# A change to a kernel

A Trainium2 kernel in Tile. Each change is traced through the code before it is run; then its result is given, and at the end why.

## The inputs

The reference program's inputs, by name, type and shape:

~~~text
L0_attn_x: float32 [2, 2048, 512]
L0_attn_Wq: float32 [512, 2048]
L0_attn_Wk: float32 [512, 2048]
L0_attn_Wv: float32 [512, 2048]
L0_attn_Wa: float32 [512, 16]
L0_attn_ba: float32 [16]
L0_attn_Wb: float32 [512, 16]
L0_attn_bb: float32 [16]
L0_attn_Wg: float32 [512, 2048]
L0_attn_Wo: float32 [2048, 512]
L0_attn_qcw: float32 [2048, 4]
L0_attn_qcb: float32 [2048]
L0_attn_kcw: float32 [2048, 4]
L0_attn_kcb: float32 [2048]
L0_attn_vcw: float32 [2048, 4]
L0_attn_vcb: float32 [2048]
L0_attn_ln_w: float32 [128]
L0_attn_ln_b: float32 [128]
L0_ffn_topk_idx: int32 [2, 256, 4]
L0_ffn_topk_weight: float32 [2, 256, 4]
L0_ffn_gate_weight: float32 [16, 352, 512]
L0_ffn_up_weight: float32 [16, 352, 512]
L0_ffn_down_weight: float32 [16, 512, 352]
~~~

## The kernel

This version passes the check below.

~~~python
from contextlib import ExitStack
import concourse.bass as bass
import concourse.tile as tile
from concourse import mybir
from concourse._compat import with_exitstack
F32 = mybir.dt.float32
I32 = mybir.dt.int32
AF = mybir.ActivationFunctionType
ALU = mybir.AluOpType
PSUM = bass.MemoryType.PSUM
DRAM = bass.MemoryType.DRAM
P = 128
NB, T, HID = 2, 2048, 512
H, D, KS = 16, 128, 4
C = 128
NC = T // C
BLK = 512
NBK = T // BLK
CB = BLK // C
NKT = HID // P
HG = 2
NP = H // HG
NHC = HG * NC
Q = 32
NQ = C // Q
NE, FI, TOPK, NFT = 16, 352, 4, 512
FT = [(0, 128), (128, 128), (256, 96)]
FC = NFT // P
NT = NFT * TOPK // P + NE - 1
EW = 2 * NKT * FI + len(FT) * HID
EPS = 1e-5
DW = C + 1
K_ID, K_LE, K_LT, K_GT, K_ONE, K_NEG, K_COL, K_ROW = range(8)
N_CONST = 8
@with_exitstack
def block_kernel(ctx, tc, x, wq, wk, wv, wg, wo, wa, wb, ba, bb, par, consts,
                 topk_idx, topk_w, ew, out):
    nc = tc.nc
    cp = ctx.enter_context(tc.tile_pool(name="const", bufs=1))
    dp = ctx.enter_context(tc.tile_pool(name="spill", bufs=1, space=DRAM))
    ps_p = ctx.enter_context(tc.tile_pool(name="ps_p", bufs=2, space=PSUM))
    ps_l = ctx.enter_context(tc.tile_pool(name="ps_l", bufs=3, space=PSUM))
    ps_c = ctx.enter_context(tc.tile_pool(name="ps_c", bufs=2, space=PSUM))
    ps_o = ctx.enter_context(tc.tile_pool(name="ps_o", bufs=1, space=PSUM))
    def bank(pool, tag):
        return pool.tile([P, 512], F32, tag=tag, name=tag)
    cst = cp.tile([P, N_CONST, P], F32)
    nc.sync.dma_start(out=cst, in_=consts.rearrange("p (n j) -> p n j", j=P))
    ident = cst[:, K_ID, :]
    def over(m, *dims):
        a = cst[:, m, :]
        return bass.AP(a.tensor, a.offset, [a.ap[0], *[(0, d) for d in dims], a.ap[1]])
    prm = cp.tile([P, 3 * H * (KS + 1) + 2], F32)
    nc.sync.dma_start(out=prm, in_=par)
    def tap(p, h, j):
        o = (p * H + h) * KS + j
        return prm[:, o:o + 1]
    def cbias(p, h):
        o = 3 * H * KS + p * H + h
        return prm[:, o:o + 1]
    lnh = cp.tile([P, 2], F32)
    nc.vector.tensor_scalar(lnh, prm[:, 3 * H * (KS + 1):], 0.5, None, ALU.mult)
    mhalf = cp.tile([P, 4], F32)
    nc.vector.memset(mhalf, -0.5)
    keep = cp.tile([P, 2], F32)
    nc.vector.memset(keep, 0.0)
    for i in range(NQ):
        nc.vector.memset(keep[i * Q:(i + 1) * Q, i % 2:i % 2 + 1], 1.0)
    gtot = [cp.tile([P, NC, H], F32, tag=f"gtot{b}", name=f"gtot{b}") for b in range(NB)]
    gd0 = [cp.tile([P, NC, H], F32, tag=f"gd0{b}", name=f"gd0{b}") for b in range(NB)]
    gd1 = [cp.tile([P, NC, H], F32, tag=f"gd1{b}", name=f"gd1{b}") for b in range(NB)]
    lbc = [cp.tile([P, NC, H], F32, tag=f"lbc{b}", name=f"lbc{b}") for b in range(NB)]
    tw = cp.tile([P, FC * TOPK], F32)
    pos = cp.tile([P, FC * TOPK], I32)
    halo = [[cp.tile([P, KS - 1], F32, tag=f"halo{p}{h}", name=f"halo{p}{h}") for h in range(HG)]
            for p in range(3)]
    xT_d = dp.tile([NBK, P, NKT * BLK], F32, name="xT_d")
    rows_d = [dp.tile([2, H, T], F32, name=f"rows_d{b}") for b in range(NB)]
    dec_d = [[[dp.tile([P, CB * HG * DW], F32, name=f"dec_d{b}_{p}_{k}") for k in range(NBK)]
              for p in range(NP)] for b in range(NB)]
    oT_d = [[dp.tile([P, H, C], F32, name=f"oT_d{b}_{c}") for c in range(NC)] for b in range(NB)]
    y_d = dp.tile([NT * P, HID], F32, name="y_d")
    xn_d = dp.tile([NFT, HID], F32, name="xn_d")
    k_d = [[dp.tile([HG, P, BLK], F32, name=f"k_d{u}_{k}") for k in range(NBK)]
           for u in range(NB * NP)]
    aT_d = [dp.tile([P, NHC, C], F32, name=f"aT_d{u}") for u in range(NB * NP)]
    X_d = [dp.tile([2, HG, NQ, NC, Q * Q], F32, name=f"X_d{u}") for u in range(NB * NP)]
    xp = ctx.enter_context(tc.tile_pool(name="xT", bufs=1))
    ap = ctx.enter_context(tc.tile_pool(name="first", bufs=1))
    cvp = ctx.enter_context(tc.tile_pool(name="conv", bufs=3))
    xT = {}
    def conv_silu(ps, p, h0, h, blk, dst):
        raw = cvp.tile([P, KS - 1 + BLK], F32, tag="raw", name="raw")
        if blk == 0:
            nc.gpsimd.memset(raw[:, 0:KS - 1], 0.0)
        else:
            nc.gpsimd.tensor_copy(raw[:, 0:KS - 1], halo[p][h])
        nc.scalar.copy(raw[:, KS - 1:], ps)
        if blk < NBK - 1:
            nc.gpsimd.tensor_copy(halo[p][h], raw[:, BLK:])
        cv = cvp.tile([P, BLK], F32, tag="cv", name="cv")
        nc.scalar.activation(cv, ps, AF.Identity, bias=cbias(p, h0 + h), scale=tap(p, h0 + h, KS - 1))
        for j in range(KS - 2, -1, -1):
            nc.vector.scalar_tensor_tensor(
                cv, raw[:, j:j + BLK], tap(p, h0 + h, j), cv, ALU.mult, ALU.add)
        nc.scalar.activation(dst, cv, AF.Silu)
    def load_w(pool, tag, w, h0, name):
        t = pool.tile([P, NKT, HG * D], F32, tag=tag, name=name, bufs=1)
        nc.sync.dma_start(out=t, in_=w[:, h0 * D:(h0 + HG) * D].rearrange("(k p) f -> p k f", p=P))
        return t
    def proj(w, h, xt):
        ps = bank(ps_p, "p")
        for k in range(NKT):
            nc.tensor.matmul(ps, lhsT=w[:, k, h * D:(h + 1) * D], rhs=xt[:, k, :],
                             start=(k == 0), stop=(k == NKT - 1))
        return ps
    wks = {}
    def load_wk(u):
        if u < NB * NP and u not in wks:
            wks[u] = load_w(ap, "wk", wk, u % NP * HG, f"wk{u}")
    def keys(u, xts):
        b, hp = divmod(u, NP)
        h0 = hp * HG
        load_wk(u)
        w = wks[u]
        for blk in range(NBK):
            xt = xts(b, blk)
            for h in range(HG):
                dec = ap.tile([P, CB, DW], F32, tag="decA", name="decA", bufs=2)
                nc.sync.dma_start(
                    out=dec, in_=dec_d[b][hp][blk][:, h * CB * DW:(h + 1) * CB * DW]
                    .rearrange("p (c j) -> p c j", c=CB))
                ps = proj(w, h, xt)
                kt = ap.tile([P, BLK], F32, tag="kf", name="kf", bufs=2)
                conv_silu(ps, 1, h0, h, blk, kt)
                if (blk, h) == (NBK - 1, HG - 1):
                    load_wk(u + 1)
                nc.sync.dma_start(out=k_d[u][blk][h], in_=kt)
                yield
                pk = bank(ps_p, "p")
                for c in range(CB):
                    a = kt[:, c * C:(c + 1) * C]
                    nc.tensor.matmul(pk[:, c * C:(c + 1) * C], lhsT=a, rhs=a, start=True, stop=True)
                aT = ap.tile([P, CB, C], F32, tag="aTf", name="aTf", bufs=2)
                nc.vector.scalar_tensor_tensor(
                    aT, pk.rearrange("p (c j) -> p c j", c=CB), -1.0 / D, dec[:, :, 0:C],
                    ALU.mult, ALU.mult)
                o = h * NC + blk * CB
                nc.sync.dma_start(out=aT_d[u][:, o:o + CB, :], in_=aT)
                yield
    def inverses(u):
        Y = ap.tile([P, Q, Q], F32, tag="Y", name="Y")
        for h in range(HG):
            for g in range(NQ):
                o = (h * NQ + g) * NC
                nc.sync.dma_start(
                    out=Y[o:o + NC], in_=aT_d[u][g * Q:(g + 1) * Q, h * NC:(h + 1) * NC,
                                                 g * Q:(g + 1) * Q].rearrange("j c i -> c j i"))
        mark = yield
        for j in range(1, Q - 1):
            n = Q - 1 - j
            t = ap.tile([P, (Q // 2) * (Q // 2)], F32, tag="t", name="t")
            if mark is not None:
                nc.gpsimd.tensor_copy(t[:, 0:1], mark)
            t = t[:, 0:n * j].rearrange("p (c i) -> p c i", i=n)
            col, row = Y[:, 0:j, j:j + 1], Y[:, j:j + 1, j + 1:]
            nc.gpsimd.tensor_tensor(
                t, bass.AP(col.tensor, col.offset, [col.ap[0], (Q, j), (0, n)]),
                bass.AP(row.tensor, row.offset, [row.ap[0], (0, j), (1, n)]), ALU.mult)
            nc.gpsimd.tensor_tensor(Y[:, 0:j, j + 1:], Y[:, 0:j, j + 1:], t, ALU.add)
            if j < Q - 2:
                mark = yield
        diag = Y[:, 0, 0:1]
        nc.gpsimd.memset(bass.AP(diag.tensor, diag.offset, [diag.ap[0], (Q + 1, Q)]), 1.0)
        X = ap.tile([P, Q, Q], F32, tag="X", name="X")
        nc.gpsimd.tensor_copy(X, Y.rearrange("p j i -> p i j"))
        for s, t in enumerate((X, Y)):
            nc.sync.dma_start(out=X_d[u][s].rearrange("h g c e -> (h g c) e"),
                              in_=t.rearrange("p i j -> p (i j)"))
        yield
    def load_xT(tag, name, blk):
        t = xp.tile([P, NKT, BLK], F32, tag=tag, name=name, bufs=NBK if tag == "xT" else 1)
        nc.sync.dma_start(out=t, in_=xT_d[blk].rearrange("p (k t) -> p k t", k=NKT))
        return t
    def get_xT(b, blk):
        if (b, blk) not in xT:
            xT[b, blk] = load_xT("xT", f"xT{b}_{blk}", blk)
        return xT[b, blk]
    def ahead(b, blk):
        return load_xT("xA", "xA", blk)
    def dec_unit(pool, b, hp, blk, lbc):
        h0 = hp * HG
        row = pool.tile([P, HG, BLK], F32, tag="row", name="row")
        nc.sync.dma_start(
            out=row, in_=rows_d[b][0, h0:h0 + HG, blk * BLK:(blk + 1) * BLK].partition_broadcast(P))
        dec = pool.tile([P, HG * CB, DW], F32, tag="dec", name="dec")
        nc.gpsimd.memset(dec[:, :, 0:1], 0.0)
        rows = row.rearrange("p h (c j) -> p (h c) j", c=CB)
        nc.vector.tensor_tensor(rows, rows, over(K_NEG, HG * CB), ALU.add)
        for h in range(HG):
            for c in range(CB):
                ci = blk * CB + c
                nc.scalar.activation(dec[:, h * CB + c, 1:], row[:, h, c * C:(c + 1) * C], AF.Exp,
                                     bias=lbc[:, ci, h0 + h:h0 + h + 1])
        nc.sync.dma_start(out=dec_d[b][hp][blk], in_=dec.rearrange("p c j -> p (c j)"))
    with ExitStack() as es:
        pre = es.enter_context(tc.tile_pool(name="pre", bufs=1))
        wab = pre.tile([P, NKT, 2 * H], F32, tag="wab", name="wab")
        nc.sync.dma_start(out=wab[:, :, 0:H], in_=wa.rearrange("(k p) h -> p k h", p=P))
        nc.sync.dma_start(out=wab[:, :, H:], in_=wb.rearrange("(k p) h -> p k h", p=P))
        bab = pre.tile([P, 2 * H], F32, tag="bab", name="bab")
        nc.sync.dma_start(out=bab[:, 0:H], in_=ba.partition_broadcast(P))
        nc.sync.dma_start(out=bab[:, H:], in_=bb.partition_broadcast(P))
        beta = [pre.tile([P, NC, H], F32, tag=f"beta{b}", name=f"beta{b}") for b in range(NB)]
        np_ = es.enter_context(tc.tile_pool(name="norm", bufs=2))
        def norm(b):
            psg = bank(ps_l, "l")
            for g in range(NBK):
                xin = [np_.tile([P, HID], F32, tag="xin", name="xin", bufs=5) for _ in range(CB)]
                for i in range(CB):
                    c = g * CB + i
                    nc.sync.dma_start(out=xin[i], in_=x[b, c * C:(c + 1) * C, :])
                mv = np_.tile([P, CB, 2], F32, tag="mv", name="mv")
                for i in range(CB):
                    st = np_.tile([P, 6], F32, tag="st", name="st")
                    nc.vector.bn_stats(st, xin[i])
                    nc.vector.bn_aggr(mv[:, i, :], st)
                ve = np_.tile([P, CB], F32, tag="ve", name="ve")
                nc.vector.tensor_scalar(ve, mv[:, :, 1], EPS, None, ALU.add)
                rs = np_.tile([P, CB], F32, tag="rs", name="rs")
                nc.gpsimd.tensor_tensor(rs, ve, mhalf[:, 0:CB], ALU.pow)
                if b == 0:
                    xt = xT[b, g] = xp.tile(
                        [P, NKT, BLK], F32, tag="xT", name=f"xT{b}_{g}", bufs=NBK)
                else:
                    xt = np_.tile([P, NKT, BLK], F32, tag="xt", name="xt", bufs=1)
                for i in range(CB):
                    c, ts = g * CB + i, slice(i * C, (i + 1) * C)
                    xn = np_.tile([P, HID], F32, tag="xn", name="xn")
                    nc.vector.tensor_scalar(
                        xn, xin[i], mv[:, i, 0:1], rs[:, i:i + 1], ALU.subtract, ALU.mult)
                    if b == 0 and c < FC:
                        nc.sync.dma_start(out=xn_d[c * C:(c + 1) * C, :], in_=xn)
                    pt = bank(ps_c, "c")
                    for k in range(NKT):
                        nc.tensor.transpose(pt[:, k * P:(k + 1) * P], xn[:, k * P:(k + 1) * P], ident)
                    nc.scalar.copy(xt[:, :, ts], pt.rearrange("p (k t) -> p k t", k=NKT))
                    for k in range(NKT):
                        nc.tensor.matmul(
                            psg[:, c * 2 * H:(c + 1) * 2 * H], lhsT=xt[:, k, ts],
                            rhs=wab[:, k, :], start=(k == 0), stop=(k == NKT - 1))
                    yield
                if b > 0:
                    nc.sync.dma_start(out=xT_d[g].rearrange("p (k t) -> p k t", k=NKT), in_=xt)
            z = np_.tile([P, NC, 2 * H], F32, tag="z", name="z", bufs=1)
            nc.vector.tensor_tensor(
                z, psg.rearrange("p (c h) -> p c h", c=NC),
                bass.AP(bab.tensor, bab.offset, [bab.ap[0], (0, NC), bab.ap[1]]), ALU.add)
            az = np_.tile([P, NC, 2 * H], F32, tag="az", name="az", bufs=1)
            nc.vector.scalar_tensor_tensor(az, z, -1.0, z, ALU.mult, ALU.max)
            ez = np_.tile([P, NC, 2 * H], F32, tag="ez", name="ez", bufs=1)
            nc.scalar.activation(ez, az, AF.Exp, scale=-1.0)
            lg = np_.tile([P, NC, 2 * H], F32, tag="lg", name="lg", bufs=1)
            nc.scalar.activation(lg, ez, AF.Ln, bias=1.0)
            la = np_.tile([P, NC, H], F32, tag="la", name="la")
            nc.vector.scalar_tensor_tensor(la, z[:, :, 0:H], 0.0, lg[:, :, 0:H], ALU.min, ALU.subtract)
            nc.vector.scalar_tensor_tensor(
                lbc[b], z[:, :, H:], 0.0, lg[:, :, H:], ALU.min, ALU.subtract)
            den = np_.tile([P, NC, H], F32, tag="den", name="den")
            nc.vector.tensor_scalar(den, ez[:, :, H:], 1.0, None, ALU.add)
            nc.vector.reciprocal(den, den)
            nc.vector.scalar_tensor_tensor(beta[b], z[:, :, H:], 0.0, ez[:, :, H:], ALU.is_ge, ALU.max)
            nc.vector.tensor_tensor(beta[b], beta[b], den, ALU.mult)
            yield
            laf = la.rearrange("p c h -> p (c h)")
            two = np_.tile([P, 2, H, NC], F32, tag="two", name="two", bufs=1)
            for name, m in (("in", K_LE), ("ex", K_LT), ("sf", K_GT), ("to", K_ONE)):
                pc = bank(ps_c, "c")
                nc.tensor.matmul(pc[:, 0:NC * H], lhsT=cst[:, m, :], rhs=laf, start=True, stop=True)
                s = pc[:, 0:NC * H].rearrange("p (c h) -> p c h", c=NC)
                if name == "in":
                    nc.vector.tensor_tensor(lbc[b], lbc[b], s, ALU.subtract)
                    nc.vector.tensor_copy(two[:, 0].rearrange("p h c -> p c h"), s)
                    nc.scalar.activation(two[:, 1].rearrange("p h c -> p c h"), s, AF.Exp)
                elif name == "to":
                    nc.scalar.activation(gtot[b], s, AF.Exp)
                elif name == "ex":
                    nc.scalar.activation(gd0[b], s, AF.Exp)
                    nc.vector.tensor_scalar(gd0[b], gd0[b], -(D ** -0.5), None, ALU.mult)
                else:
                    sf = np_.tile([P, NC, H], F32, tag="sf", name="sf")
                    nc.scalar.activation(sf, s, AF.Exp)
                    nc.vector.scalar_tensor_tensor(
                        gd1[b], sf, D ** -0.5, beta[b], ALU.mult, ALU.mult)
            twof = two.rearrange("p s h c -> p (s h c)")
            for s in range(2):
                pt = bank(ps_c, "c")
                rt = np_.tile([P, 2, C], F32, tag="rt", name="rt", bufs=1)
                for i in range(2):
                    o = (2 * s + i) * P
                    nc.tensor.transpose(pt[:, i * C:(i + 1) * C], twof[:, o:o + P], ident)
                nc.scalar.copy(rt, pt[:, 0:2 * C].rearrange("p (i t) -> p i t", i=2))
                for i in range(2):
                    nc.sync.dma_start(
                        out=rows_d[b][s, 8 * i:8 * (i + 1), :].rearrange("h (c t) -> (h c) t", c=NC),
                        in_=rt[:, i, :])
            yield
        def drain(*gens):
            for g in gens:
                for _ in g:
                    pass
        mp = es.enter_context(tc.tile_pool(name="moe", bufs=2))
        rt = route(nc, bank, ps_l, mp, cst, topk_idx, topk_w, tw, pos)
        drain(norm(0))
        ex = experts(nc, bank, ps_p, ps_l, mp, ident, rt, xn_d, y_d, ew)
        def others():
            for hp in range(2):
                for blk in range(NBK):
                    dec_unit(np_, 0, hp, blk, lbc[0])
                    yield
            for _ in norm(1):
                yield
            for b, hp in [(0, hp) for hp in range(2, NP)] + [(1, hp) for hp in range(2)]:
                for blk in range(NBK):
                    dec_unit(np_, b, hp, blk, lbc[b])
                    yield
        ot = others()
        def firsts():
            for u in range(2):
                for _ in keys(u, get_xT):
                    yield
                if u == 0:
                    drain(inverses(0))
                    yield
        f0 = firsts()
        for i in range(6):
            next(ot)
        for i, _ in enumerate(ex):
            next(ot, None)
            if i % 2:
                next(f0, None)
        drain(ot, f0)
    def bcast(a, n):
        return bass.AP(a.tensor, a.offset, [*a.ap, (0, n)])
    def v3(t):
        return t.rearrange("p (h j) -> p h j", h=HG)
    HW = HG * D
    def recurrence(b):
        with ExitStack() as es:
            bp = es.enter_context(tc.tile_pool(name=f"blk{b}", bufs=2, reuse_waits="tile"))
            k2 = es.enter_context(tc.tile_pool(name=f"chunk{b}", bufs=2, reuse_waits="tile"))
            ops = [{k: k2.tile([P, CB, C], F32, tag=f"{k}{i}", name=f"{k}{b}_{i}", bufs=1)
                    for k in ("a32", "ilo", "ihi", "top", "bot", "a64")} for i in range(2)]
            invs = [k2.tile([P, HG, C], F32, tag=f"inv{i}", name=f"inv{b}_{i}", bufs=1) for i in range(4)]
            for t in [*ops[0].values(), *ops[1].values(), *invs]:
                nc.gpsimd.memset(t, 0.0)
            blocks = [(b * NP + hp, blk) for hp in range(NP) for blk in range(NBK)]
            WS = (("wq", wq), ("wv", wv), ("wg", wg))
            ws, have, found, state, outs, mark = {}, {}, {}, {}, {}, {}
            def projection(n):
                u, blk = blocks[n]
                h0 = (u % NP) * HG
                if u not in ws:
                    ws[u] = [load_w(bp, tag, w, h0, f"{tag}{u}") for tag, w in WS]
                w = ws[u]
                decs, vs, gs = [], [], []
                for h in range(HG):
                    dec = bp.tile([P, CB, DW], F32, tag="decB", name="decB", bufs=4)
                    nc.sync.dma_start(
                        out=dec, in_=dec_d[b][u % NP][blk][:, h * CB * DW:(h + 1) * CB * DW]
                        .rearrange("p (c j) -> p c j", c=CB))
                    decs.append(dec)
                gin = bp.tile([P, HG, BLK], F32, tag="gin", name="gin", bufs=1)
                nc.sync.dma_start(
                    out=gin,
                    in_=rows_d[b][1, h0:h0 + HG, blk * BLK:(blk + 1) * BLK].partition_broadcast(P))
                kt = bp.tile([P, HG, BLK], F32, tag="k", name="k")
                nc.sync.dma_start(out=kt, in_=k_d[u][blk].rearrange("h p t -> p h t"))
                op = ops[n % 2]
                for h in range(HG):
                    hc = slice(h * NC + blk * CB, h * NC + (blk + 1) * CB)
                    cc = slice(blk * CB, (blk + 1) * CB)
                    def put(k, row, a, q=Q):
                        nc.sync.dma_start(out=op[k][row:row + q, :, row:row + q], in_=a)
                    def block(form, g):
                        return X_d[u][form, h, g, cc, :].rearrange("c (i j) -> i c j", j=Q)
                    for pr in range(2):
                        lo, hi, row = 2 * pr, 2 * pr + 1, 64 * h + Q * (1 - pr)
                        put("a32", row, aT_d[u][lo * Q:hi * Q, hc, hi * Q:(hi + 1) * Q])
                        put("ilo", row, block(0, lo))
                        put("ihi", row, block(1, hi))
                    for g in range(2):
                        put("top", 64 * h + Q * g, block(0, g))
                        put("bot", 64 * h + Q * g, block(1, 2 + g))
                    put("a64", 64 * h, aT_d[u][0:64, hc, 64:C], 64)
                qt = bp.tile([P, HG, BLK], F32, tag="q", name="q")
                qg = bp.tile([P, HG, BLK], F32, tag="qg", name="qg")
                for h in range(HG):
                    ps = proj(w[0], h, get_xT(b, blk))
                    conv_silu(ps, 0, h0, h, blk, qt[:, h, :])
                    yield
                    ps = proj(w[1], h, get_xT(b, blk))
                    v = bp.tile([P, BLK], F32, tag="v", name="v", bufs=4)
                    conv_silu(ps, 2, h0, h, blk, v)
                    vs.append(v)
                    yield
                nc.gpsimd.tensor_tensor(qg, qt, gin, ALU.mult)
                for h in range(HG):
                    ps = proj(w[2], h, get_xT(b, blk))
                    g = bp.tile([P, BLK], F32, tag="g", name="g", bufs=4)
                    nc.scalar.activation(g, ps, AF.Tanh, scale=0.5)
                    gs.append(g)
                    yield
                if blk == NBK - 1 and n + 1 < len(blocks):
                    h2 = (u + 1) % NP * HG
                    ws[u + 1] = [load_w(bp, tag, w, h2, f"{tag}{u + 1}") for tag, w in WS]
                have[n] = (decs, kt, op, qt, qg, vs, gs)
            def before(n, c):
                u, blk = blocks[n]
                hs = slice((u % NP) * HG, (u % NP) * HG + HG)
                decs, kt, op, qt, _, vs, _ = have[n]
                ci, cs = blk * CB + c, slice(c * C, (c + 1) * C)
                inv = invs[(n * CB + c) % len(invs)]
                for g in range(2):
                    nc.sync.dma_start(
                        out=inv[g * Q:(g + 1) * Q, :, g * Q:(g + 1) * Q],
                        in_=X_d[u][1, :, g, ci, :].rearrange("h (j i) -> j h i", i=Q))
                px = bank(ps_l, "l")
                nc.tensor.matmul(px[:, 0:C], lhsT=op["a32"][:, c, :], rhs=op["ilo"][:, c, :],
                                 start=True, stop=True)
                xs = k2.tile([P, C], F32, tag="xs", name="xs")
                nc.vector.tensor_copy(xs, px[:, 0:C])
                pk = bank(ps_l, "l")
                for h in range(HG):
                    nc.tensor.matmul(pk[:, h * C:(h + 1) * C], lhsT=kt[:, h, cs], rhs=qt[:, h, cs],
                                     start=True, stop=True)
                pT = k2.tile([P, HG, C], F32, tag="pT", name="pT", bufs=3)
                for h in range(HG):
                    nc.vector.scalar_tensor_tensor(
                        pT[:, h, :], pk[:, h * C:(h + 1) * C], D ** -0.5, decs[h][:, c, 1:],
                        ALU.mult, ALU.mult)
                yield
                pkv = bank(ps_l, "l")
                for h in range(HG):
                    nc.tensor.transpose(pkv[:, h * D:(h + 1) * D], kt[:, h, cs], ident)
                    nc.tensor.transpose(pkv[:, HW + h * D:HW + (h + 1) * D], vs[h][:, cs], ident)
                kv = k2.tile([P, 2, HG, D], F32, tag="kv", name="kv")
                nc.scalar.copy(kv.rearrange("p s h j -> p (s h j)"), pkv)
                kg = k2.tile([P, HG, D], F32, tag="kg", name="kg", bufs=3)
                nc.gpsimd.tensor_tensor(kg, kv[:, 0], bcast(gd1[b][:, ci, hs], D), ALU.mult)
                mark["kg"] = kg[:, 0, 0:1]
                yield
                top, bot = op["top"][:, c, :], op["bot"][:, c, :]
                def half(a, i):
                    return a.rearrange("p (h j) -> p h j", h=HG)[:, :, i * Q:(i + 1) * Q]
                pz = bank(ps_l, "l")
                nc.tensor.matmul(pz[:, 0:C], lhsT=op["ihi"][:, c, :], rhs=xs, start=True, stop=True)
                nc.tensor.matmul(pz[:, C:2 * C], lhsT=xs, rhs=op["ihi"][:, c, :], start=True, stop=True)
                nc.vector.scalar_tensor_tensor(
                    half(top, 0), half(top, 0), keep[:, 0:1], half(pz[:, 0:C], 1), ALU.mult, ALU.add)
                nc.vector.scalar_tensor_tensor(
                    half(bot, 1), half(bot, 1), keep[:, 1:2], half(pz[:, C:2 * C], 0), ALU.mult, ALU.add)
                for h in range(HG):
                    r = 64 * h + Q
                    nc.vector.tensor_copy(inv[0:Q, h, Q:2 * Q], pz[r:r + Q, C + r:C + r + Q])
                yield
                px = bank(ps_l, "l")
                nc.tensor.matmul(px[:, 0:C], lhsT=op["a64"][:, c, :], rhs=top, start=True, stop=True)
                xs = k2.tile([P, C], F32, tag="xs", name="xs")
                nc.vector.tensor_copy(xs, px[:, 0:C])
                for h in range(HG):
                    r = slice(64 * h, 64 * h + 64)
                    nc.scalar.copy(inv[64:C, h, 64:C], bot[r, r])
                yield
                pz = bank(ps_l, "l")
                nc.tensor.matmul(pz[:, 0:C], lhsT=xs, rhs=bot, start=True, stop=True)
                for h in range(HG):
                    r = slice(64 * h, 64 * h + 64)
                    nc.scalar.copy(inv[0:64, h, 64:C], pz[r, r])
                yield
                found[n, c] = (pT, kv, kg, inv)
            def after(n, c):
                u, blk = blocks[n]
                h0 = (u % NP) * HG
                _, kt, _, _, qg, _, gs = have[n]
                pT, kv, kg, inv = found.pop((n, c))
                ci, cs = blk * CB + c, slice(c * C, (c + 1) * C)
                S = state.get(u)
                if S is None:
                    r = kv[:, 1]
                else:
                    pq = bank(ps_c, "c")
                    for h in range(HG):
                        nc.tensor.matmul(pq[:, h * D:(h + 1) * D], lhsT=kt[:, h, cs], rhs=S[:, h, :],
                                         start=True, stop=True)
                    r = k2.tile([P, HG, D], F32, tag="r", name="r")
                    for h in range(HG):
                        nc.vector.scalar_tensor_tensor(
                            r[:, h, :], pq[:, h * D:(h + 1) * D], gd0[b][:, ci, h0 + h:h0 + h + 1],
                            kv[:, 1, h, :], ALU.mult, ALU.add)
                yield
                pw = bank(ps_c, "c")
                for h in range(HG):
                    nc.tensor.matmul(pw[:, h * D:(h + 1) * D], lhsT=inv[:, h, :], rhs=r[:, h, :],
                                     start=True, stop=True)
                w = k2.tile([P, HG, D], F32, tag="w", name="w")
                nc.scalar.copy(w, v3(pw[:, 0:HW]))
                mark["w"] = w[:, 0, 0:1]
                yield
                pss = bank(ps_c, "c")
                for h in range(HG):
                    nc.tensor.matmul(pss[:, h * D:(h + 1) * D], lhsT=kg[:, h, :], rhs=w[:, h, :],
                                     start=True, stop=True)
                S2 = k2.tile([P, HG, D], F32, tag="S", name="S")
                if S is None:
                    nc.vector.tensor_copy(S2, v3(pss[:, 0:HW]))
                else:
                    for h in range(HG):
                        nc.vector.scalar_tensor_tensor(
                            S2[:, h, :], S[:, h, :], gtot[b][:, ci, h0 + h:h0 + h + 1],
                            pss[:, h * D:(h + 1) * D], ALU.mult, ALU.add)
                state[u] = S2
                po = bank(ps_o, "o")
                for h in range(HG):
                    nc.tensor.matmul(po[:, h * D:(h + 1) * D], lhsT=pT[:, h, :], rhs=w[:, h, :],
                                     start=True, stop=S is None)
                    if S is not None:
                        nc.tensor.matmul(po[:, h * D:(h + 1) * D], lhsT=qg[:, h, cs], rhs=S[:, h, :],
                                         start=False, stop=True)
                yield
                mv = k2.tile([P, HG, 2], F32, tag="mv", name="mv")
                for h in range(HG):
                    st = k2.tile([P, 6], F32, tag="st", name="st")
                    nc.vector.bn_stats(st, po[:, h * D:(h + 1) * D])
                    nc.vector.bn_aggr(mv[:, h, :], st)
                rs = k2.tile([P, HG], F32, tag="rs", name="rs")
                nc.vector.tensor_scalar(rs, mv[:, :, 1], EPS, None, ALU.add)
                nc.gpsimd.tensor_tensor(rs, rs, mhalf[:, 0:HG], ALU.pow)
                mark["rs"] = rs[:, 0:1]
                outs[n, c] = (po, mv, rs)
                yield
            def output(n, c):
                u, blk = blocks[n]
                h0, ci, cs = (u % NP) * HG, blk * CB + c, slice(c * C, (c + 1) * C)
                gs = have[n][-1]
                po, mv, rs = outs.pop((n, c))
                o = k2.tile([P, HG, D], F32, tag="o", name="o")
                for h in range(HG):
                    nc.vector.tensor_scalar(o[:, h, :], po[:, h * D:(h + 1) * D], mv[:, h, 0:1],
                                            rs[:, h:h + 1], ALU.subtract, ALU.mult)
                yield
                pt = bank(ps_c, "c")
                for h in range(HG):
                    nc.tensor.transpose(pt[:, h * C:(h + 1) * C], o[:, h, :], ident)
                oT = k2.tile([P, HG, C], F32, tag="oT", name="oT")
                nc.scalar.activation(oT, v3(pt[:, 0:HW]), AF.Identity, bias=lnh[:, 1:2], scale=lnh[:, 0:1])
                for h in range(HG):
                    nc.vector.scalar_tensor_tensor(
                        oT[:, h, :], gs[h][:, cs], 1.0, oT[:, h, :], ALU.add, ALU.mult)
                nc.sync.dma_start(out=oT_d[b][ci][:, h0:h0 + HG, :], in_=oT)
                yield
            def step(g):
                next(g, None)
            def give(g, name):
                try:
                    g.send(mark.pop(name, None))
                except StopIteration:
                    pass
            for _ in projection(0):
                pass
            steps = [(n, c) for n in range(len(blocks)) for c in range(CB)]
            none = iter(())
            nxt = ks = none
            inv = None
            for m, at in enumerate([*steps, None, None]):
                a = before(*at) if at else none
                z = after(*steps[m - 1]) if 0 < m <= len(steps) else none
                y = output(*steps[m - 2]) if m > 1 else none
                mark.clear()
                if at:
                    n, c = at
                    u, blk = blocks[n]
                    ci = blk * CB + c
                    if c == 0:
                        for _ in nxt:
                            pass
                        nxt = projection(n + 1) if n + 1 < len(blocks) else none
                        if blk == 0:
                            for _ in ks:
                                pass
                            if u + 2 < NB * NP:
                                ks = keys(u + 2, get_xT if (u + 2) // NP == b else ahead)
                            inv = inverses(u + 1) if u + 1 < NB * NP else None
                            if inv:
                                next(inv)
                for tick in range(6):
                    if tick == 0:
                        step(y)
                    step(a)
                    step(z)
                    if tick == 2:
                        step(y)
                    if tick in (1, 4):
                        step(nxt)
                    if tick in (0, 3):
                        step(ks)
                    if inv and at and ci > 0:
                        if tick == 1:
                            give(inv, "kg")
                        elif tick == 2:
                            give(inv, "w")
                        elif tick == 5:
                            give(inv, "rs")
                for g in (a, z, y):
                    for _ in g:
                        pass
            for _ in ks:
                pass
    def final(b, rest=()):
        with tc.tile_pool(name=f"final{b}", bufs=2, reuse_waits="tile") as fp:
            rest = rest and rest(fp)
            wos = []
            for h in range(H):
                t = fp.tile([P, HID], F32, tag=f"wo{h}", name=f"wo{b}_{h}", bufs=1)
                nc.sync.dma_start(out=t, in_=wo[h * D:(h + 1) * D, :])
                wos.append(t)
            for c in range(NC):
                oT = fp.tile([P, H, C], F32, tag="oTf", name="oTf", bufs=3)
                nc.sync.dma_start(out=oT, in_=oT_d[b][c])
                xin = fp.tile([P, HID], F32, tag="xf", name="xf")
                nc.sync.dma_start(out=xin, in_=x[b, c * C:(c + 1) * C, :])
                if b == 0 and c < FC:
                    for j in range(c * TOPK, (c + 1) * TOPK):
                        yk = fp.tile([P, HID], F32, tag="mf", name="mf", bufs=4)
                        nc.gpsimd.indirect_dma_start(
                            yk, None, y_d, bass.IndirectOffsetOnAxis(ap=pos[:, j:j + 1], axis=0))
                        nc.vector.scalar_tensor_tensor(xin, yk, tw[:, j:j + 1], xin, ALU.mult, ALU.add)
                py = bank(ps_p, "p")
                for h in range(H):
                    nc.tensor.matmul(py, lhsT=oT[:, h, :], rhs=wos[h], start=(h == 0), stop=(h == H - 1))
                nc.vector.tensor_tensor(xin, py, xin, ALU.add)
                nc.sync.dma_start(out=out[b, c * C:(c + 1) * C, :], in_=xin)
                for _ in range(2 if rest else 0):
                    next(rest, None)
    def decays(pool):
        for hp in range(2, NP):
            for blk in range(NBK):
                dec_unit(pool, 1, hp, blk, lbc[1])
                yield
    recurrence(0)
    final(0, decays)
    recurrence(1)
    final(1)
def route(nc, bank, ps, mp, cst, topk_idx, topk_w, tw, pos):
    n = FC * TOPK
    def small(tag, cols, dt=F32):
        return mp.tile([P, cols], dt, tag=tag, name=tag, bufs=1)
    idx = small("idx", n, I32)
    nc.sync.dma_start(out=idx.rearrange("p (c k) -> p c k", c=FC),
                      in_=topk_idx.rearrange("(c p) k -> p c k", p=P))
    nc.sync.dma_start(out=tw.rearrange("p (c k) -> p c k", c=FC),
                      in_=topk_w.rearrange("(c p) k -> p c k", p=P))
    idf = small("idf", n)
    nc.vector.tensor_copy(idf, idx)
    ones = small("ones", n)
    nc.vector.memset(ones, 1.0)
    sel = small("sel", n * NE)
    sel3 = sel.rearrange("p (n e) -> p n e", e=NE)
    for e in range(NE):
        nc.vector.scalar_tensor_tensor(sel3[:, :, e], idf, float(e), ones, ALU.is_equal, ALU.mult)
    pr = bank(ps, "l")
    nc.tensor.matmul(pr[:, 0:n * NE], lhsT=cst[:, K_LT, :], rhs=sel, start=True, stop=False)
    for i in range(1, n):
        nc.tensor.matmul(pr[:, i * NE:n * NE], lhsT=cst[:, K_ONE, :], rhs=sel[:, 0:(n - i) * NE],
                         start=False, stop=i == n - 1)
    pc = bank(ps, "l")
    for i in range(n):
        nc.tensor.matmul(pc[:, 0:NE], lhsT=cst[:, K_ONE, :], rhs=sel[:, i * NE:(i + 1) * NE],
                         start=i == 0, stop=i == n - 1)
    cnt = small("cnt", NE)
    nc.vector.tensor_copy(cnt, pc[:, 0:NE])
    tiles = small("tiles", NE)
    nc.vector.memset(tiles, 0.0)
    for i in range(n):
        nc.vector.scalar_tensor_tensor(tiles, cnt, float(i * P), tiles, ALU.is_gt, ALU.add)
    ends = tiles
    for i in range(4):
        t = small(f"ends{i}", NE)
        nc.vector.tensor_copy(t, ends)
        nc.vector.tensor_tensor(t[:, 2 ** i:], ends[:, 2 ** i:], ends[:, 0:NE - 2 ** i], ALU.add)
        ends = t
    base = small("base", NE)
    nc.vector.tensor_tensor(base, ends, tiles, ALU.subtract)
    nc.vector.tensor_scalar(base, base, float(P), None, ALU.mult)
    at = small("at", n * NE)
    at3 = at.rearrange("p (n e) -> p n e", e=NE)
    nc.vector.tensor_tensor(
        at3, pr[:, 0:n * NE].rearrange("p (n e) -> p n e", e=NE),
        bass.AP(base.tensor, base.offset, [base.ap[0], (0, n), base.ap[1]]), ALU.add)
    nc.vector.tensor_tensor(at, at, sel, ALU.mult)
    posf = small("posf", n)
    nc.vector.tensor_reduce(posf, at3, mybir.AxisListType.X, ALU.add)
    nc.vector.tensor_copy(pos, posf)
    te = small("te", NT)
    nc.vector.memset(te, 0.0)
    for e in range(NE):
        nc.vector.scalar_tensor_tensor(te, cst[:, K_COL, 0:NT], ends[:, e:e + 1], te, ALU.is_ge, ALU.add)
    nc.vector.tensor_scalar(te, te, float(NE - 1), float(P), ALU.min, ALU.mult)
    nc.vector.tensor_scalar(te, te, cst[:, K_ROW, 0:1], None, ALU.add)
    wrow = small("wrow", NT, I32)
    nc.vector.tensor_copy(wrow, te)
    tokf = small("tokf", FC)
    for c in range(FC):
        nc.vector.tensor_scalar(tokf[:, c:c + 1], cst[:, K_ROW, 0:1], float(c * P), None, ALU.add)
    first = small("first", NT + 1)
    nc.vector.tensor_scalar(first, cst[:, K_COL, 0:NT + 1], float(P), None, ALU.mult)
    ge = small("ge", n * (NT + 1)).rearrange("p (n i) -> p n i", n=n)
    for i in range(n):
        nc.vector.tensor_scalar(ge[:, i, :], first, posf[:, i:i + 1], None, ALU.is_le)
    nth = small("nth", n)
    nc.vector.tensor_reduce(nth, ge, mybir.AxisListType.X, ALU.add)
    nc.vector.tensor_scalar(nth, nth, -1.0, -float(P), ALU.add, ALU.mult)
    nc.vector.tensor_tensor(nth, nth, posf, ALU.add)
    hot = small("hot", n * NT).rearrange("p (n i) -> p n i", n=n)
    nc.vector.tensor_tensor(hot, ge[:, :, 0:NT], ge[:, :, 1:], ALU.subtract)
    for c in range(FC):
        h = hot[:, c * TOPK:(c + 1) * TOPK, :]
        nc.vector.tensor_scalar(h, h, tokf[:, c:c + 1], None, ALU.mult)
    pt = bank(ps, "l")
    for i in range(n):
        place = mp.tile([P, P], F32, tag="place", name="place")
        nc.vector.tensor_scalar(place, cst[:, K_COL, :], nth[:, i:i + 1], None, ALU.is_equal)
        nc.tensor.matmul(pt[:, 0:NT], lhsT=place, rhs=hot[:, i, :], start=i == 0, stop=i == n - 1)
    trow = small("trow", NT, I32)
    nc.vector.tensor_copy(trow, pt[:, 0:NT])
    return wrow, trow
def experts(nc, bank, ps_p, ps_m, mp, ident, rt, xn_d, y_d, ew):
    wrow, trow = rt
    for i in range(NT):
        w = mp.tile([P, EW], F32, tag="w", name="w")
        nc.gpsimd.indirect_dma_start(
            w, None, ew, bass.IndirectOffsetOnAxis(ap=wrow[:, i:i + 1], axis=0))
        xg = mp.tile([P, HID], F32, tag="xg", name="xg")
        nc.gpsimd.indirect_dma_start(
            xg, None, xn_d, bass.IndirectOffsetOnAxis(ap=trow[:, i:i + 1], axis=0))
        gw = w[:, 0:NKT * FI].rearrange("p (k i) -> p k i", k=NKT)
        uw = w[:, NKT * FI:2 * NKT * FI].rearrange("p (k i) -> p k i", k=NKT)
        dw = w[:, 2 * NKT * FI:].rearrange("p (k o) -> p k o", k=len(FT))
        pt = bank(ps_m, "l")
        for k in range(NKT):
            nc.tensor.transpose(pt[:, k * P:(k + 1) * P], xg[:, k * P:(k + 1) * P], ident)
        xt = mp.tile([P, NKT, P], F32, tag="xgT", name="xgT")
        nc.vector.tensor_copy(xt, pt.rearrange("p (k t) -> p k t", k=NKT))
        pg = bank(ps_p, "p").rearrange("p (f t) -> p f t", t=P)
        pu = bank(ps_p, "p").rearrange("p (f t) -> p f t", t=P)
        for wt, ps in ((gw, pg), (uw, pu)):
            for f, (f0, fn) in enumerate(FT):
                for k in range(NKT):
                    nc.tensor.matmul(ps[:fn, f, :], lhsT=wt[:, k, f0:f0 + fn], rhs=xt[:, k, :],
                                     start=(k == 0), stop=(k == NKT - 1))
        sg = mp.tile([P, len(FT), P], F32, tag="sg", name="sg", bufs=1)
        act = mp.tile([P, len(FT), P], F32, tag="act", name="act")
        for f, n, m in ((0, 2, P), (2, 1, FT[2][1])):
            nc.scalar.activation(sg[:m, f:f + n, :], pg[:m, f:f + n, :], AF.Silu)
            nc.vector.tensor_tensor(act[:m, f:f + n, :], sg[:m, f:f + n, :], pu[:m, f:f + n, :], ALU.mult)
        yield
        pd = bank(ps_m, "l")
        for f, (f0, fn) in enumerate(FT):
            nc.tensor.matmul(pd, lhsT=act[:fn, f, :], rhs=dw[:fn, f, :],
                             start=(f == 0), stop=(f == len(FT) - 1))
        y = mp.tile([P, HID], F32, tag="y", name="y")
        nc.scalar.copy(y, pd)
        nc.sync.dma_start(out=y_d[i * P:(i + 1) * P, :], in_=y)
        yield
def _constants():
    import numpy as np
    i = np.arange(P)
    row, col = i[:, None], i[None, :]
    m = np.zeros((N_CONST, P, P), np.float32)
    m[K_ID] = row == col
    m[K_LE] = row <= col
    m[K_LT] = row < col
    m[K_GT] = row > col
    m[K_ONE] = 1.0
    m[K_COL] = col
    m[K_ROW] = row
    m[K_NEG] = np.where(row <= col, 0.0, -1e30)
    return np.ascontiguousarray(m.transpose(1, 0, 2)).reshape(P, N_CONST * P)
def _expert_weights(f):
    import numpy as np
    down = np.zeros((NE, len(FT) * P, HID), np.float32)
    down[:, :FI] = f["down_weight"].transpose(0, 2, 1)
    parts = [f["gate_weight"].transpose(0, 2, 1), f["up_weight"].transpose(0, 2, 1), down]
    rows = [a.reshape(NE, -1, P, a.shape[2]).transpose(0, 2, 1, 3).reshape(NE * P, -1) for a in parts]
    return np.concatenate(rows, axis=1)
def kernel(**inputs):
    import numpy as np
    import concourse.bacc as bacc
    from concourse.bass_utils import run_bass_kernel_spmd
    a = {k: np.asarray(v) for k, v in inputs.items()}
    g = {k[len("L0_attn_"):]: v for k, v in a.items() if k.startswith("L0_attn_")}
    f = {k[len("L0_ffn_"):]: v for k, v in a.items() if k.startswith("L0_ffn_")}
    taps = [g[n + "cw"].reshape(H, P, KS).transpose(1, 0, 2).reshape(P, H * KS) for n in "qkv"]
    biases = [g[n + "cb"].reshape(H, P).T for n in "qkv"]
    par = np.concatenate([*taps, *biases, g["ln_w"][:, None], g["ln_b"][:, None]], axis=1)
    arrays = {
        "x": g["x"], "wq": g["Wq"], "wk": g["Wk"], "wv": g["Wv"], "wg": g["Wg"], "wo": g["Wo"],
        "wa": g["Wa"], "wb": g["Wb"], "ba": g["ba"], "bb": g["bb"], "par": par, "consts": _constants(),
        "topk_idx": f["topk_idx"].reshape(NFT, TOPK), "topk_w": f["topk_weight"].reshape(NFT, TOPK),
        "ew": _expert_weights(f),
    }
    arrays = {f"in_{k}": np.ascontiguousarray(v) for k, v in arrays.items()}
    nc = bacc.Bacc("TRN2", target_bir_lowering=False, num_devices=1)
    args = [nc.dram_tensor(k, v.shape, mybir.dt.from_np(v.dtype), kind="ExternalInput").ap()
            for k, v in arrays.items()]
    args.append(nc.dram_tensor("out", (NB, T, HID), F32, kind="ExternalOutput").ap())
    with tile.TileContext(nc) as tc:
        block_kernel(tc, *args)
    r = run_bass_kernel_spmd(nc, [arrays], core_ids=[0])
    return r.results[0]["out"]
~~~

## The check

Each version is built for the chip and then run in the instruction-level simulator with its race detector on. The run must end, and the outputs must be finite and agree with the reference within bounds. A version can fail by a data race, a semaphore race, a deadlock, NaN or inf, wrong values, a read of memory that it has not written, or a refusal by the build. The simulator fills memory that was never written with NaN and refuses most reads of bytes that still belong to an earlier tile. Tile gives a tile its slot at its first write; tiles of one tag take their slots in the order in which the code first writes them, while other ready work may be reordered; a deadlock over slots is found when the kernel is built.

## Change 1, to the kernel above

~~~diff
--- before.py
+++ after.py
@@ -29,6 +29,7 @@
 NT = NFT * TOPK // P + NE - 1
 EW = 2 * NKT * FI + len(FT) * HID
 EPS = 1e-5
+AHEAD = {**{u: u + 4 for u in range(NP - 4)}, **{u: u + 2 for u in range(NP - 2, NB * NP - 2)}}
 DW = C + 1
 K_ID, K_LE, K_LT, K_GT, K_ONE, K_NEG, K_COL, K_ROW = range(8)
 N_CONST = 8
@@ -326,7 +327,7 @@
                     yield
         ot = others()
         def firsts():
-            for u in range(2):
+            for u in range(4):
                 for _ in keys(u, get_xT):
                     yield
                 if u == 0:
@@ -337,8 +338,8 @@
             next(ot)
         for i, _ in enumerate(ex):
             next(ot, None)
-            if i % 2:
-                next(f0, None)
+            next(f0, None)
+            next(f0, None)
         drain(ot, f0)
     def bcast(a, n):
         return bass.AP(a.tensor, a.offset, [*a.ap, (0, n)])
@@ -588,8 +589,8 @@
                         if blk == 0:
                             for _ in ks:
                                 pass
-                            if u + 2 < NB * NP:
-                                ks = keys(u + 2, get_xT if (u + 2) // NP == b else ahead)
+                            if u in AHEAD:
+                                ks = keys(AHEAD[u], get_xT if AHEAD[u] // NP == b else ahead)
                             inv = inverses(u + 1) if u + 1 < NB * NP else None
                             if inv:
                                 next(inv)
@@ -705,8 +706,7 @@
     nc.vector.memset(te, 0.0)
     for e in range(NE):
         nc.vector.scalar_tensor_tensor(te, cst[:, K_COL, 0:NT], ends[:, e:e + 1], te, ALU.is_ge, ALU.add)
-    nc.vector.tensor_scalar(te, te, float(NE - 1), float(P), ALU.min, ALU.mult)
-    nc.vector.tensor_scalar(te, te, cst[:, K_ROW, 0:1], None, ALU.add)
+    nc.vector.tensor_scalar(te, te, float(P), cst[:, K_ROW, 0:1], ALU.mult, ALU.add)
     wrow = small("wrow", NT, I32)
     nc.vector.tensor_copy(wrow, te)
     tokf = small("tokf", FC)
@@ -739,7 +739,8 @@
     for i in range(NT):
         w = mp.tile([P, EW], F32, tag="w", name="w")
         nc.gpsimd.indirect_dma_start(
-            w, None, ew, bass.IndirectOffsetOnAxis(ap=wrow[:, i:i + 1], axis=0))
+            w, None, ew, bass.IndirectOffsetOnAxis(ap=wrow[:, i:i + 1], axis=0),
+            bounds_check=NE * P - 1, oob_is_err=False)
         xg = mp.tile([P, HID], F32, tag="xg", name="xg")
         nc.gpsimd.indirect_dma_start(
             xg, None, xn_d, bass.IndirectOffsetOnAxis(ap=trow[:, i:i + 1], axis=0))
~~~

### Trace

1. The diff, hunk by hunk.
 - `AHEAD` is a new dict from the unit in the recurrence to the unit whose keys run beside it. It indexes `k_d`, `aT_d`, `dec_d` and `wks`.
 - `firsts()` goes from `range(2)` to `range(4)`. Units 2 and 3 now use pool `first` (tags `decA`, `kf`, `aTf`, `wk`), `ps_p` banks, `halo[1]`, and `dec_d[0][2]`, `dec_d[0][3]`.
 - The expert loop calls `next(f0, None)` twice each trip, where it was once on odd trips.
 - The recurrence picks `keys(AHEAD[u], ...)`.
 - `route` drops the `min` with NE-1 and fuses the multiply with the add of `cst[:, K_ROW, 0:1]`. This alters `te` and `wrow`.
 - `experts` gives the weight gather `bounds_check=NE * P - 1, oob_is_err=False`. This affects tag `w`.

2. Does `AHEAD` cover every unit once? NP = 16/2 = 8 and NB*NP = 16. `range(4)` gives 0→4, 1→5, 2→6, 3→7. `range(6, 14)` gives 6→8 up to 13→15. `firsts` gives 0..3. Units 4..7 and 8..15 follow, so each of 0..15 occurs once.

3. Is each unit's `aT_d` written before `inverses(u + 1)` reads it?
 - At u=0, unit 1 comes from `firsts`.
 - At u=3, `inverses(4)` reads unit 4, run beside u=0 and drained at u=1 by `for _ in ks: pass`.
 - At u=7, `inverses(8)` reads unit 8, run beside u=6 and drained at the start of u=7.
 - At u=14, unit 15 was run beside u=13.
 - At u=4 and u=5 there is no new generator, and the exhausted `ks` drains to nothing.
 The code order is right here.

4. Which xT do the keys take? Unit 8 has 8//8 = 1 while b = 0, so `ahead` loads `xT_d`, which `norm(1)` wrote. Units 4..7 have b equal to 0 and use `get_xT`. In recurrence(1), unit 10 starts at u=8 and needs `dec_d[1][2]`. `final(0, decays)` wrote it: 24 decay units against 16 chunks times 2 calls = 32. That closes.

5. Are the decays ready for units 2 and 3 inside `firsts`? `keys` starts each (blk, h) with a load `in_=dec_d[b][hp][blk][...]`. The writer is `dec_unit`, at `nc.sync.dma_start(out=dec_d[b][hp][blk], ...)`, called only from `others()` for b=0. Tile orders a read after a write that the code issues earlier, so the two generators must be counted.

6. Yields of `others()`. The first loop is `for hp in range(2)` over NBK = 4, so nexts 1 to 8. Then `norm(1)`: 4 groups times 4 chunks = 16 yields, one after `beta`, one at the end, 18 in all, so nexts 9 to 26. The second loop starts with (0, hp=2), blk 0 at next 27, blk 1 at 28, blk 2 at 29, blk 3 at 30. Then hp=3 takes 31 to 34.

7. Yields of `firsts()`. `keys` yields twice per (blk, h): 4*2*2 = 16. Unit 0 takes nexts 1 to 16, then `drain(inverses(0))` with its `yield` is 17. Unit 1 takes 18 to 33. Next 34 enters `keys(2)` and issues the `decA` load of `dec_d[0][2][0]` before its first yield.

8. Trips of the expert loop. NT = 512*4/128 + 15 = 31, and `experts` yields twice per tile, so i runs 0 to 61. Before the loop `for i in range(6): next(ot)` spends 6. In trip i, `ot` has been called 6 + i + 1 times, and `f0` makes calls 2i+1 and 2i+2.
 - i=0: `ot` at 7, blocks 0 to 3 of hp=0 and 0 to 2 of hp=1 are written. `f0` 1 reads `dec_d[0][0][0]`, which is ready.
 - i=8: `f0` 18 enters `keys(1)`; `ot` is at 15, all eight first units written. Ready.
 - i=16: `f0` 34 enters `keys(2)`; `ot` is at 23, still inside `norm(1)`. `dec_d[0][2][0]` is written at `ot` 27, which is trip i=20. The read comes four trips before the write.

9. The other blocks of unit 2: blk 1 is read at `f0` 38 (i=18) and written at `ot` 28 (i=21). Blk 2 is read at 42 (i=20) and written at 29 (i=22). Blk 3 is read at 46 (i=22) and written at 30 (i=23). All four are read first in code order. Unit 3 enters at `f0` 50 (i=24), and `ot` 31 writes `dec_d[0][3][0]` in the same trip, before the `f0` calls. Its later blocks fall behind their writers too: blk 1 is read at i=26 and written at i=25.

10. Does something else fill those bytes, or reorder the write ahead? The tiles `dec_d{b}_{p}_{k}` are made by separate `dp.tile` calls with names of their own and have no other writer. The read is issued first, so the later write is a write after a read, which the dependency tracker keeps behind the read. In the old pace only units 0 and 1 ran here, whose decays are the first eight. Thus the load takes DRAM that was never written.

11. `route`: without the `min`, tiles past the last used one have te = 16, so wrow = 2048 + p, over the bound 2047. Those rows are skipped and `w` is left without this tile's data. With bufs=2, the slot holds an earlier expert's weights. Can the results matter? Their `y_d` rows are not named by `pos`, so the final values are not touched. The matmuls still read `w` bytes that this gather may not have written. How the simulator marks skipped rows is not shown. This is a possible second instance of the same kind, and it depends on counts. The fused `tensor_scalar` takes an immediate and a [P, 1] scalar in fp32; the Trainium skill's VectorE page allows constants and per-partition scalars as scalar operands.

12. Weighing. The read of `dec_d[0][2][*]` before any write happens on every schedule, because it is fixed by the Python order. It feeds `aT` of unit 2 through the `scalar_tensor_tensor` with `dec[:, :, 0:C]`; NaN would follow only as its consequence. The skipped expert rows come second and are uncertain. The forecast is a refused or caught read of memory that was not written.

Verdict before the run: it reads memory that it has not written, or goes out of bounds (chance of passing: 3 in 100).

### Result

The version produced NaN or inf.

~~~text
NonfiniteError: dec_d0_2_0_113 has 66048 nan elements, 100%
~~~

## Trying a fix

Steps 8 and 9 found this fault. `dec_d0_2_0` is `dec_d[0][2][0]`, and 66048 elements are 128 × 4 × 129, exactly one head's half, loaded into `decA`; all are NaN. A repair must issue `dec_unit` for hp 2 and 3 before `keys(2)` and `keys(3)`.

~~~diff
--- before.py
+++ after.py
@@ -316,5 +316,5 @@
         ex = experts(nc, bank, ps_p, ps_l, mp, ident, rt, xn_d, y_d, ew)
         def others():
-            for hp in range(2):
+            for hp in range(4):
                 for blk in range(NBK):
                     dec_unit(np_, 0, hp, blk, lbc[0])
@@ -322,5 +322,5 @@
             for _ in norm(1):
                 yield
-            for b, hp in [(0, hp) for hp in range(2, NP)] + [(1, hp) for hp in range(2)]:
+            for b, hp in [(0, hp) for hp in range(4, NP)] + [(1, hp) for hp in range(2)]:
                 for blk in range(NBK):
                     dec_unit(np_, b, hp, blk, lbc[b])
~~~

Sixteen decay units now fill `ot` calls 1 to 16, done by i=9, while `keys(2)` starts at i=16. The total of `others()` stays 58. `norm(1)` holds its `ps_l` bank in later trips, for the same 18 calls. The hidden risk is the gather into `w`: at least sixteen tiles are real, so both slots hold finite weights before any skipped row, but the simulator may still refuse those bytes as an earlier tile's. That is the main doubt. Chance of passing: 81 in 100.

The patched version passed the check.

The run confirms that the patched order passes; it was not run on a chip. The patch cures the fault and keeps all of change 1, but `norm(1)` starts eight `ot` calls later. "must issue `dec_unit` for hp 2 and 3" asks too much: hp=3's writes already preceded their reads. "same 18 calls" is wrong: the bank's last read is in `norm(1)`'s call 17.

## Why change 1 failed

Tile orders a read and a write of the same bytes as the code issues them, so a write issued later only waits behind the read. Before change 1 these lines were protected by `range(2)`: `firsts` read only the first eight decays, and `others` writes those first. A chip is harmed too (not run): whatever bytes lie in that DRAM would scale unit 2's `aT`.

The trace in hindsight. The forecast named the right cause, a read before any write, though the check reported it as NaN or inf: steps 5 to 9 decided it, and their counts hold on recount.

Step 12 is false in "NaN would follow only as its consequence", through `aT`: the message reports the NaN in the `dec_d` tile itself, before any product.

Step 11's doubt, the gather with `oob_is_err=False` that leaves `w` rows unwritten, rested on unshown simulator behaviour and on counts. The patched version keeps those lines, so the check does not object to them on its inputs; a chip is not settled by that.

To carry over. When a change alters how many steps a generator takes per trip, or lengthens the list it works through, count the nexts of both generators and compare the first read of each buffer with its write, by trip and, within one trip, by the order of the calls.
